# A change to a kernel

A Trainium2 kernel in Tile for eight cores. Each change is traced through the code before it is run; then its result is given, and at the end why.

## The inputs

From the reference program:

~~~python
kernel_name = 'mk_decoder_postln_d1_seqx_r8_7f6edc'
~~~

The reference program's inputs, by name, type and shape, before any split over the cores:

~~~text
x: bfloat16 [8, 256, 128]
ctx_1024: bfloat16 [8, 512, 128]
L0_attn_W_DKV: bfloat16 [128, 32]
L0_attn_W_UK: bfloat16 [32, 128]
L0_attn_W_UV: bfloat16 [32, 128]
L0_attn_W_UQ: bfloat16 [128, 128]
L0_attn_W_O: bfloat16 [128, 128]
L0_xattn_w_q: bfloat16 [128, 128]
L0_xattn_w_k: bfloat16 [128, 128]
L0_xattn_w_v: bfloat16 [128, 128]
L0_xattn_w_o: bfloat16 [128, 128]
L0_ffn_Wg: bfloat16 [128, 8]
L0_ffn_W1: bfloat16 [8, 128, 256]
L0_ffn_W2: bfloat16 [8, 256, 128]
~~~

## The kernel

This version passes the check below.

~~~python
import concourse.bass as bass
import concourse.tile as tile
from concourse import mybir
F32 = mybir.dt.float32
BF = mybir.dt.bfloat16
F16 = mybir.dt.float16
FR = mybir.dt.float32r
ACT = mybir.ActivationFunctionType
OP = mybir.AluOpType
EN = mybir.EngineType
AX = mybir.AxisListType
NH, HD, D, T, TK = 16, 8, 128, 256, 512
NE, HID = 8, 256
SCALE = HD ** -0.5
def input_shard_spec():
    return {
        "x": (("core_a", "core_b", "hbm"), None, None),
        "ctx_1024": (("core_a", "core_b", "hbm"), None, None),
    }
def kernel(tc, ins, outs):
    nc = tc.nc
    x, ctx = ins["x"], ins["ctx_1024"]
    out = outs[0]
    with (
        tc.sbuf_pool(name="const", bufs=1) as cp,
        tc.sbuf_pool(name="work", bufs=2) as wp,
        tc.sbuf_pool(name="pbuf", bufs=4) as pp,
        tc.psum_pool(name="ps_s", bufs=2) as ps_s,
        tc.psum_pool(name="ps_v", bufs=1) as ps_v,
        tc.psum_pool(name="ps_m", bufs=3) as ps_m,
    ):
        def misc(dt=F32):
            return ps_m.tile([128, 512], dt, name="m")
        x3 = cp.tile([128, 2, D], BF, name="x3")
        with tc.manual_schedule(engines={EN.PE, EN.Activation, EN.DVE, EN.Pool}):
            body(tc, nc, ins, x, ctx, x3, cp, wp, pp, ps_s, ps_v, misc)
        every = cp.tile([128, 8, 2, D], BF, name="every")
        with tc.collective(replica_groups=[list(range(8))], shared_outs=[every[:]], sems=1) as cc:
            (recv,) = cc.sems
            n = cc.remote_dma_broadcast_einops(every[:].rearrange("p r t d -> p r (t d)"),
                                               x3[:].rearrange("p t d -> p (t d)"), remote_sem=recv,
                                               repeat="R p f -> S p R f")
            cc.wait_inc(recv, n, acquire=[every[:]])
        nc.sync.dma_start(out=out[:, :, :].rearrange("r (t p) d -> p r t d", p=128), in_=every[:])
def body(tc, nc, ins, x, ctx, x3, cp, wp, pp, ps_s, ps_v, misc):
    def load(q, name, src, shape):
        t = cp.tile(shape, BF, name=name)
        q.dma_start(out=t[:], in_=src)
        return t
    xs = load(nc.sync, "xs", x[0].rearrange("(t p) d -> p t d", p=128), [128, 2, D])
    wdkv = load(nc.scalar, "wdkv", ins["L0_attn_W_DKV"][:, :], [128, 32])
    wuq = load(nc.scalar, "wuq", ins["L0_attn_W_UQ"][:, :], [128, 128])
    uks = ins["L0_attn_W_UK"][:, :].unsqueeze(0).broadcast_to([2, 32, 128])
    wuk = load(nc.sync, "wuk", uks, [64, 128])
    uvs = ins["L0_attn_W_UV"][:, :].unsqueeze(0).broadcast_to([2, 32, 128])
    wuv = load(nc.sync, "wuv", uvs, [64, 128])
    cs = load(nc.sync, "cs", ctx[0].rearrange("(t p) d -> p t d", p=128), [128, 4, D])
    raw = {}
    for nm in ("w_k", "w_v"):
        raw[nm] = load(nc.sync, "raw_" + nm, ins["L0_xattn_" + nm][:, :], [128, 128])
    wo1 = load(nc.sync, "wo1", ins["L0_attn_W_O"][:, :], [128, 128])
    for nm in ("w_q", "w_o"):
        raw[nm] = load(nc.sync, "raw_" + nm, ins["L0_xattn_" + nm][:, :], [128, 128])
    wg = load(nc.sync, "wg", ins["L0_ffn_Wg"][:, :], [128, NE])
    w1 = load(nc.sync, "w1", ins["L0_ffn_W1"].rearrange("e d h -> d e h"), [128, NE, HID])
    w2 = load(nc.sync, "w2", ins["L0_ffn_W2"].rearrange("e (c p) d -> p e c d", p=128), [128, NE, 2, D])
    ones = cp.tile([128, 512], BF, name="ones")
    nc.vector.memset(ones[:], 1.0)
    dummy = cp.tile([128, 1], F32, name="dummy")
    nc.scalar.activation(dummy[:], ones[:, 0:1], ACT.Exp)
    ident = cp.tile([128, 128], BF, name="ident")
    nc.gpsimd.affine_select(out=ident[:], in_=ones[:, 0:128], pattern=[[-1, 128]], base=0,
                            channel_multiplier=1, compare_op=OP.is_equal, fill=0.0)
    warm = ps_v.tile([128, NH, 10], F32, name="pv")
    warmf = warm[:].rearrange("p h d -> p (h d)")
    for i in range(14):
        nc.tensor.matmul(warmf[:, 0:160], lhsT=ones[:, 0:128], rhs=ones[:, 0:160], start=True, stop=True)
    maskn = cp.tile([128, 4, 128], BF, name="maskn")
    nc.vector.memset(maskn[:], 0.0)
    nc.gpsimd.affine_select(out=maskn[:], in_=maskn[:], pattern=[[0, 4], [1, 128]], base=0,
                            channel_multiplier=-1, compare_op=OP.is_ge, fill=-1e30)
    nhalf = cp.tile([128, 1], F32, name="nhalf")
    nc.vector.memset(nhalf[:], -0.5)
    mc = cp.tile([64, 1], F32, name="mc")
    nc.vector.memset(mc[0:32], 0.0)
    nc.vector.memset(mc[32:64], -1.0)
    qb1 = [cp.tile([128, 4, 4, 128], F16, name=f"qb1_{t}") for t in range(2)]
    nc.vector.memset(qb1[0][:], 0.0)
    va1 = cp.tile([128, 2, NH, 10], FR, name="va1")
    nc.vector.tensor_copy(va1[:].rearrange("p t h d -> p (t h) d")[:, :, 8:10],
                          ones[:, 0:1].unsqueeze(2).broadcast_to([128, 2 * NH, 2]))
    mq = cp.tile([128, 1], F32, name="mq")
    mk = cp.tile([128, 1], F32, name="mk")
    idv = ident[:].rearrange("p (g a b d) -> p g a b d", g=4, a=2, b=2)
    nc.vector.tensor_reduce(mq[:], idv[:, :, :, 1], axis=AX.XYZ, op=OP.add, negate=True)
    nc.vector.tensor_reduce(mk[:], idv[:, :, 1].rearrange("p g b d -> p g (b d)"), axis=AX.XY, op=OP.add, negate=True)
    wd2 = cp.tile([128, 2, 32], BF, name="wd2")
    nc.vector.tensor_copy(wd2[:], wdkv[:].unsqueeze(1).broadcast_to([128, 2, 32]))
    xT = cp.tile([128, T], BF, name="xT")
    pt = misc(BF)
    for t in range(2):
        nc.tensor.transpose(pt[:, t * 128:(t + 1) * 128], xs[:, t, :], ident[:])
    nc.vector.tensor_copy(xT[:], pt[:, 0:T])
    def quad(eng, w, name):
        n = w.shape[0]
        wx = cp.tile([n, 512], BF, name=name)
        eng.tensor_copy(wx[:].rearrange("p (h r d) -> p h r d", h=16, r=4),
                        w[:].rearrange("p (h d) -> p h d", d=8).unsqueeze(2).broadcast_to([n, 16, 4, 8]))
        return wx
    wuqx = quad(nc.vector, wuq, "wuqx")
    wukx = quad(nc.gpsimd, wuk, "wukx")
    def split(ps, dst, m, name):
        hi = wp.tile(list(ps.shape), F16, name="hi" + name)
        nc.scalar.copy(hi[:], ps)
        nc.vector.scalar_tensor_tensor(dst, hi[:], m, ps, op0=OP.mult, op1=OP.add)
    pc = misc()
    nc.tensor.matmul(pc[0:64, 0:T], lhsT=wd2[:].rearrange("p r c -> p (r c)"), rhs=xT[:], start=True, stop=True)
    ch = cp.tile([64, T], F16, name="ch")
    q1 = cp.tile([128, 2, 512], F16, name="q1")
    k1 = cp.tile([128, 2, 512], F16, name="k1")
    def proj(dst, w, src):
        for s in range(4):
            nc.tensor.matmul(dst[:, s * 128:(s + 1) * 128], lhsT=w[:, s * 128:(s + 1) * 128], rhs=src, start=True, stop=True)
    def blockdiag(dst, src, engs):
        for g in range(4):
            engs[g].tensor_copy(dst[32 * g:32 * g + 32, :, g, :],
                                src[32 * g:32 * g + 32, :].rearrange("p (s q) -> p s q", s=4))
    pq0 = misc()
    proj(pq0, wuqx, xT[:, 0:128])
    split(pc[0:64, 0:T], ch[:], mc[:], "c")
    split(pq0[:], q1[:, 0], mq[:], "q0")
    pk0 = misc()
    proj(pk0, wukx, ch[:, 0:128])
    pqk = ps_s.tile([128, 2, 512], F32, name="s")
    proj(pqk[:, 0], wukx, ch[:, 128:256])
    proj(pqk[:, 1], wuqx, xT[:, 128:256])
    v, p = nc.vector, nc.gpsimd
    blockdiag(qb1[0], q1[:, 0], [v, v, v, v])
    split(pk0[:], k1[:, 0], mk[:], "k0")
    pv_ = misc()
    for t in range(2):
        nc.tensor.matmul(pv_[:, t * 128:(t + 1) * 128], lhsT=ch[:, t * 128:(t + 1) * 128], rhs=wuv[:],
                         start=True, stop=True)
    def self_unit(t, kt, half):
        def S():
            ps = ps_s.tile([128, 2, 512], F32, name="s")
            pe_mask = t == 0
            if pe_mask:
                for b in range(2):
                    nc.tensor.matmul(ps[:, b], lhsT=ident[:], rhs=maskn[:].rearrange("p s q -> p (s q)"),
                                     start=True, stop=False, skip_group_check=True)
            for b in range(2):
                s = half * 2 + b
                nc.tensor.matmul(ps[:, b], lhsT=k1[:, kt, s * 128:(s + 1) * 128],
                                 rhs=qb1[t][:, s].rearrange("p g q -> p (g q)"),
                                 start=not pe_mask, stop=True, skip_group_check=True)
            return ps
        return dict(S=S, dt=FR, va=va1, kt=kt, h0=8 * half, mask=(t == kt and t == 1))
    k2 = cp.tile([128, TK], F16, name="k2")
    va2 = cp.tile([128, 4, NH, 9], F16, name="va2")
    qb2 = [cp.tile([128, NH, 128], F16, name=f"qb2_{t}") for t in range(2)]
    def cross_unit(t, kt, half):
        def S():
            ps = ps_s.tile([128, 2, 512], F32, name="s")
            for b in range(2):
                h = half * 8 + b * 4
                nc.tensor.matmul(ps[:, b], lhsT=k2[:, kt * 128:(kt + 1) * 128],
                                 rhs=qb2[t][:, h:h + 4].rearrange("p h q -> p (h q)"), start=True, stop=True)
            return ps
        return dict(S=S, dt=BF, va=va2, kt=kt, h0=8 * half, mask=False)
    class Attn:
        def __init__(self, units, nv):
            self.units, self.nv, self.pv, self.ns, self.np, self.ne = units, nv, None, 0, 0, 0
            self.ps, self.pt = {}, {}
        def S(self):
            self.ps[self.ns] = self.units[self.ns]["S"]()
            self.ns += 1
        def E(self):
            i = self.ne
            self.ne += 1
            u = self.units[i]
            pt = pp.tile([128, 8, 128], u["dt"], name="pt")
            ps = self.ps.pop(i)
            nc.scalar.activation(pt[:].rearrange("p h q -> p (h q)"), ps[:].rearrange("p b f -> p (b f)"),
                                 ACT.Exp, scale=SCALE)
            if u["mask"]:
                nc.gpsimd.affine_select(out=pt[:], in_=pt[:], pattern=[[0, 8], [1, 128]], base=0,
                                        channel_multiplier=-1, compare_op=OP.is_ge, fill=0.0)
            self.pt[i] = pt
        def PV(self):
            i = self.np
            self.np += 1
            u = self.units[i]
            if i == 0:
                self.pv = ps_v.tile([128, NH, self.nv], F32, name="pv")
            pt = self.pt.pop(i)
            for j in range(8):
                nc.tensor.matmul(self.pv[:, u["h0"] + j], lhsT=pt[:, j], rhs=u["va"][:, u["kt"], u["h0"] + j],
                                 start=i == 0 and j == 0, stop=i == len(self.units) - 1, skip_group_check=True)
    def layer_norm(y, dst):
        st = wp.tile([128, 6], F32, name="st")
        nc.vector.bn_stats(st[:], y)
        mv = wp.tile([128, 2], F32, name="mv")
        nc.vector.bn_aggr(mv[:], st[:])
        ve = wp.tile([128, 1], F32, name="ve")
        nc.vector.tensor_scalar(ve[:], mv[:, 1:2], 1e-5, None, op0=OP.add)
        rs = wp.tile([128, 1], F32, name="rs")
        nc.gpsimd.tensor_tensor(rs[:], ve[:], nhalf[:], op=OP.pow)
        nc.vector.tensor_scalar(dst, y, mv[:, 0:1], rs[:], op0=OP.subtract, op1=OP.mult)
    identr = cp.tile([128, 128], FR, name="identr")
    identf = cp.tile([128, 128], F32, name="identf")
    identh = cp.tile([128, 128], F16, name="identh")
    wo1r = cp.tile([128, 128], FR, name="wo1r")
    woT = cp.tile([128, 128], FR, name="woT")
    wgf = cp.tile([128, NE], F32, name="wgf")
    wq4 = cp.tile([128, 4, 128], F16, name="wq4")
    x1f = cp.tile([128, 2, D], F32, name="x1f")
    x2f = cp.tile([128, 2, D], F32, name="x2f")
    def attn_out(at, wo, res, idn, dst):
        pv = at.pv
        rc = wp.tile([128, NH], F32, name="rc")
        nc.vector.reciprocal(rc[:], pv[:, :, 8])
        ct = wp.tile([128, NH, 8], FR, name="ct")
        nc.vector.tensor_tensor(ct[:], pv[:, :, 0:8], rc[:].unsqueeze(2).broadcast_to([128, NH, 8]), op=OP.mult)
        py = misc()
        nc.tensor.matmul(py[:, 0:128], lhsT=idn, rhs=res, start=True, stop=False)
        yield
        pt = misc(FR)
        nc.tensor.transpose(pt[:, 0:128], ct[:].rearrange("p h d -> p (h d)"), identr[:])
        ctT = wp.tile([128, 128], FR, name="ctT")
        nc.vector.tensor_copy(ctT[:], pt[:, 0:128])
        yield
        nc.tensor.matmul(py[:, 0:128], lhsT=ctT[:], rhs=wo, start=False, stop=True)
        layer_norm(py[:, 0:128], dst)
        yield
    def cross_q(t):
        pt = misc()
        nc.tensor.transpose(pt[:, 0:128], x1f[:, t], identf[:])
        x1T = wp.tile([128, 128], F16, name="x1T")
        nc.vector.tensor_copy(x1T[:], pt[:, 0:128])
        yield
        pq = misc()
        for s in range(4):
            nc.tensor.matmul(pq[:, s * 128:(s + 1) * 128], lhsT=wq4[:, s], rhs=x1T[:], start=True, stop=True)
        q2 = wp.tile([128, 512], F16, name="q2")
        nc.vector.tensor_copy(q2[:], pq[:])
        for j in range(4):
            nc.vector.tensor_copy(qb2[t][32 * j:32 * j + 32, 4 * j:4 * j + 4, :],
                                  q2[32 * j:32 * j + 32, :].rearrange("p (s q) -> p s q", s=4))
        yield
    def cross_setup():
        nc.vector.tensor_copy(identr[:], ident[:])
        nc.vector.tensor_copy(wo1r[:], wo1[:])
        cxT = cp.tile([128, TK], BF, name="cxT")
        pt = misc(BF)
        for t in range(4):
            nc.tensor.transpose(pt[:, t * 128:(t + 1) * 128], cs[:, t, :], ident[:])
        nc.vector.tensor_copy(cxT[:], pt[:])
        yield
        pw = misc(BF)
        for i, nm in enumerate(("w_k", "w_v", "w_q", "w_o")):
            nc.tensor.transpose(pw[:, i * 128:(i + 1) * 128], raw[nm][:], ident[:])
        wkv = cp.tile([128, 2, 128], BF, name="wkv")
        nc.vector.tensor_copy(wkv[:].rearrange("p a b -> p (a b)"), pw[:, 0:256])
        nc.vector.tensor_copy(woT[:], pw[:, 384:512])
        for i in range(4):
            nc.vector.tensor_copy(wq4[:, i].rearrange("p (j i d) -> p j i d", j=4, i=4)[:, :, i],
                                  pw[:, 256:384].rearrange("p (j i d) -> p j i d", j=4, i=4)[:, :, i])
        yield
        pk = misc()
        nc.tensor.matmul(pk[:], lhsT=wkv[:, 0], rhs=cxT[:], start=True, stop=True)
        nc.scalar.copy(k2[:], pk[:])
        yield
        pv = misc()
        for t in range(4):
            nc.tensor.matmul(pv[:, t * 128:(t + 1) * 128], lhsT=cxT[:, t * 128:(t + 1) * 128], rhs=wkv[:, 1],
                             start=True, stop=True)
        nc.scalar.copy(va2[:, :, :, 0:8], pv[:].rearrange("p (t h d) -> p t h d", t=4, h=NH))
        nc.vector.tensor_copy(identf[:], ident[:])
        nc.vector.tensor_copy(identh[:], ident[:])
        yield
    top2 = cp.tile([128, 8], F32, name="top2")
    def moe(t):
        tail = t == 1
        pt = misc()
        nc.tensor.transpose(pt[:, 0:128], x2f[:, t], identf[:])
        x2T = wp.tile([128, 128], F16, name="x2T")
        x2Tf = wp.tile([128, 128], F32, name="x2Tf")
        if tail:
            nc.scalar.copy(x2T[:], pt[:, 0:128])
        else:
            nc.vector.tensor_copy(x2T[:], pt[:, 0:128])
        nc.vector.tensor_copy(x2Tf[:], pt[:, 0:128])
        yield
        pl = misc()
        nc.tensor.matmul(pl[:, 0:NE], lhsT=x2Tf[:], rhs=wgf[:], start=True, stop=True)
        lg = wp.tile([128, NE], F32, name="lg")
        nc.vector.tensor_copy(lg[:], pl[:, 0:NE])
        top = wp.tile([128, 8], F32, name="top")
        nc.vector.max(top[:], lg[:])
        nm = wp.tile([128, 1], F32, name="nm")
        nc.vector.tensor_scalar(nm[:], top[:, 0:1], -1.0, None, op0=OP.mult)
        ex = wp.tile([128, NE], F32, name="ex")
        z = wp.tile([128, 1], F32, name="z")
        nc.scalar.activation(ex[:], lg[:], ACT.Exp, bias=nm[:], accum_out=z[:])
        nc.vector.tensor_copy(top2[:, 0:2], top[:, 0:2])
        rep = wp.tile([128, 8], F32, name="rep")
        nc.vector.match_replace(rep[:], top2[:], lg[:], 1e30)
        h2 = wp.tile([128, NE, 2, 128], BF, name="h2")
        u = wp.tile([128, NE, 2, 128], BF, name="u")
        def hidden(j):
            ph = misc()
            for e in range(2):
                for c in range(2):
                    nc.tensor.matmul(ph[:, (e * 2 + c) * 128:(e * 2 + c + 1) * 128],
                                     lhsT=w1[:, 2 * j + e, c * 128:(c + 1) * 128], rhs=x2T[:], start=True, stop=True)
            uv = u[:, 2 * j:2 * j + 2].rearrange("p e c t -> p (e c t)")
            hv = h2[:, 2 * j:2 * j + 2].rearrange("p e c t -> p (e c t)")
            if tail and j != 1:
                nc.scalar.activation(uv, ph[:], ACT.Relu)
                nc.vector.tensor_tensor(hv, uv, uv, op=OP.mult)
            else:
                nc.vector.tensor_scalar(uv, ph[:], 0.0, None, op0=OP.max)
                if tail:
                    nc.scalar.activation(hv, uv, ACT.Square)
                else:
                    nc.gpsimd.tensor_tensor(hv, uv, uv, op=OP.mult)
        hidden(0)
        yield
        em = wp.tile([128, NE], F32, name="em")
        s12 = wp.tile([128, 1], F32, name="s12")
        nc.vector.scalar_tensor_tensor(em[:], rep[:], 1e29, ex[:], op0=OP.is_gt, op1=OP.mult, accum_out=s12[:])
        den = wp.tile([128, 1], F32, name="den")
        nc.vector.scalar_tensor_tensor(den[:], z[:], 1e-8, s12[:], op0=OP.mult, op1=OP.add)
        rd = wp.tile([128, 1], F32, name="rd")
        nc.vector.reciprocal(rd[:], den[:])
        ce = wp.tile([128, NE], F32, name="ce")
        nc.vector.tensor_scalar(ce[:], em[:], rd[:], None, op0=OP.mult)
        hidden(1)
        yield
        hidden(2)
        yield
        hidden(3)
        yield
        ys = wp.tile([128, NE, 128], BF, name="ys")
        py = misc()
        nc.tensor.matmul(py[:, 0:128], lhsT=identf[:], rhs=x2f[:, t], start=True, stop=False, skip_group_check=True)
        for b in range(2):
            pe_ = misc()
            for e in range(4):
                for c in range(2):
                    nc.tensor.matmul(pe_[:, e * 128:(e + 1) * 128], lhsT=h2[:, 4 * b + e, c], rhs=w2[:, 4 * b + e, c],
                                     start=e == 0 and c == 0, stop=c == 1, skip_group_check=True)
            if tail and b == 1:
                for e in range(4):
                    nc.scalar.activation(ys[:, 4 + e], pe_[:, e * 128:(e + 1) * 128], ACT.Copy, scale=ce[:, 4 + e:5 + e])
            else:
                nc.vector.tensor_tensor(ys[:, 4 * b:4 * b + 4], pe_[:].rearrange("p (e d) -> p e d", e=4),
                                        ce[:, 4 * b:4 * b + 4].unsqueeze(2).broadcast_to([128, 4, 128]), op=OP.mult)
            yield
        for e in range(NE):
            nc.tensor.matmul(py[:, 0:128], lhsT=ident[:], rhs=ys[:, e], start=False, stop=e == NE - 1,
                             skip_group_check=True)
        layer_norm(py[:, 0:128], x3[:, t])
        yield
    a0 = Attn([self_unit(0, 0, h) for h in range(2)], 10)
    a1 = Attn([self_unit(1, kt, h) for kt in (1, 0) for h in range(2)], 10)
    c0 = Attn([cross_unit(0, kt, h) for kt in range(4) for h in range(2)], 9)
    c1 = Attn([cross_unit(1, kt, h) for kt in range(4) for h in range(2)], 9)
    def chain(*gens):
        for g in gens:
            yield from g
    def step(g, n=1):
        for _ in range(n):
            next(g, None)
    setup = cross_setup()
    a0.S()
    split(pqk[:, 0], k1[:, 1], mk[:], "k1")
    split(pqk[:, 1], q1[:, 1], mq[:], "q1")
    a0.E()
    nc.vector.tensor_copy(va1[:, :, :, 0:8], pv_[:, 0:256].rearrange("p (t h d) -> p t h d", t=2, h=NH))
    nc.vector.memset(qb1[1][:], 0.0)
    blockdiag(qb1[1], q1[:, 1], [v, v, v, v])
    a0.S()
    a0.E()
    step(setup)
    a0.PV()
    a1.S()
    a1.E()
    nc.vector.memset(wq4[:], 0.0)
    nc.vector.memset(va2[:], 1.0)
    for t in range(2):
        nc.gpsimd.memset(qb2[t][:], 0.0)
    a0.PV()
    step(setup)
    out0 = chain(attn_out(a0, wo1r[:], xs[:, 0], ident[:], x1f[:, 0]), cross_q(0))
    a1.S()
    a1.E()
    step(out0)
    step(setup)
    step(out0)
    a1.PV()
    a1.S()
    a1.E()
    step(out0)
    step(setup)
    a1.PV()
    a1.S()
    a1.E()
    step(out0)
    a1.PV()
    step(out0)
    a1.PV()
    nc.vector.memset(top2[:], 3e38)
    nc.vector.tensor_copy(wgf[:], wg[:])
    out1 = chain(attn_out(a1, wo1r[:], xs[:, 1], ident[:], x1f[:, 1]), cross_q(1))
    c0.S()
    for i in range(8):
        c0.E()
        (c0 if i < 7 else c1).S()
        if i:
            c0.PV()
        step(out1)
    out2 = chain(attn_out(c0, woT[:], x1f[:, 0], identf[:], x2f[:, 0]), moe(0))
    for i in range(8):
        c1.E()
        if i == 0:
            c0.PV()
        if i < 7:
            c1.S()
        if i:
            c1.PV()
        step(out2, 2)
    step(out2, 20)
    c1.PV()
    out3 = chain(attn_out(c1, woT[:], x1f[:, 1], identf[:], x2f[:, 1]), moe(1))
    step(out3, 40)
~~~

## The check

Each version is built for the chip and then run in the instruction-level simulator with its race detector on. The run must end, and the outputs must be finite and agree with the reference within bounds. A version can fail by a data race, a semaphore race, a deadlock, NaN or inf, wrong values, a read of memory that it has not written, or a refusal by the build. The simulator fills memory that was never written with NaN and refuses most reads of bytes that still belong to an earlier tile. Tile gives a tile its slot at its first write; tiles of one tag take their slots in the order in which the code first writes them, while other ready work may be reordered; a deadlock over slots is found when the kernel is built. The race detector takes semaphore waits and drains, with what follows from them, as order. Queue order serves between TensorE's matmuls and transposes, except in the row-tile case below; on another engine it does not order a compute instruction's write after an earlier compute instruction's read, whatever the distance. It also counts as data races, when nothing orders them, two engines on one PSUM bank and 32-partition quadrant, reads included; two matmuls from different row tiles of one tiling mode into one bank and quadrant; and two Pool instructions in which different Q7 cores both read or both write the same 16 partitions, the cores being counted from each operand's start partition. A wait on an engine's compute instruction covers its earlier compute instructions. Most reads of SBUF or PSUM bytes last written under another tensor's name are refused, padding included.

## Change 1, to the kernel above

~~~diff
--- before.py
+++ after.py
@@ -26,8 +26,8 @@
         tc.sbuf_pool(name="work", bufs=2) as wp,
         tc.sbuf_pool(name="pbuf", bufs=4) as pp,
         tc.psum_pool(name="ps_s", bufs=2) as ps_s,
-        tc.psum_pool(name="ps_v", bufs=1) as ps_v,
-        tc.psum_pool(name="ps_m", bufs=3) as ps_m,
+        tc.psum_pool(name="ps_v", bufs=2) as ps_v,
+        tc.psum_pool(name="ps_m", bufs=2) as ps_m,
     ):
         def misc(dt=F32):
             return ps_m.tile([128, 512], dt, name="m")
@@ -71,10 +71,11 @@
     ident = cp.tile([128, 128], BF, name="ident")
     nc.gpsimd.affine_select(out=ident[:], in_=ones[:, 0:128], pattern=[[-1, 128]], base=0,
                             channel_multiplier=1, compare_op=OP.is_equal, fill=0.0)
-    warm = ps_v.tile([128, NH, 10], F32, name="pv")
-    warmf = warm[:].rearrange("p h d -> p (h d)")
-    for i in range(14):
-        nc.tensor.matmul(warmf[:, 0:160], lhsT=ones[:, 0:128], rhs=ones[:, 0:160], start=True, stop=True)
+    warm = ps_v.tile([128, 512], F32, name="pv")
+    def heat(n, cols=512):
+        for _ in range(n):
+            nc.tensor.matmul(warm[:, 0:cols], lhsT=ones[:, 0:128], rhs=ones[:, 0:cols], start=True, stop=True)
+    heat(5)
     maskn = cp.tile([128, 4, 128], BF, name="maskn")
     nc.vector.memset(maskn[:], 0.0)
     nc.gpsimd.affine_select(out=maskn[:], in_=maskn[:], pattern=[[0, 4], [1, 128]], base=0,
@@ -86,14 +87,18 @@
     nc.vector.memset(mc[32:64], -1.0)
     qb1 = [cp.tile([128, 4, 4, 128], F16, name=f"qb1_{t}") for t in range(2)]
     nc.vector.memset(qb1[0][:], 0.0)
-    va1 = cp.tile([128, 2, NH, 10], FR, name="va1")
-    nc.vector.tensor_copy(va1[:].rearrange("p t h d -> p (t h) d")[:, :, 8:10],
-                          ones[:, 0:1].unsqueeze(2).broadcast_to([128, 2 * NH, 2]))
+    vz = cp.tile([128, 2, 2, 2, 2, 2, 32], FR, name="vz")
+    zeros = cp.tile([128, 1], BF, name="zeros")
+    nc.vector.memset(zeros[:], 0.0)
     mq = cp.tile([128, 1], F32, name="mq")
     mk = cp.tile([128, 1], F32, name="mk")
     idv = ident[:].rearrange("p (g a b d) -> p g a b d", g=4, a=2, b=2)
     nc.vector.tensor_reduce(mq[:], idv[:, :, :, 1], axis=AX.XYZ, op=OP.add, negate=True)
     nc.vector.tensor_reduce(mk[:], idv[:, :, 1].rearrange("p g b d -> p g (b d)"), axis=AX.XY, op=OP.add, negate=True)
+    k2 = cp.tile([128, TK], F16, name="k2")
+    va2 = cp.tile([128, 4, NH, 9], F16, name="va2")
+    qb2 = [cp.tile([128, NH, 128], F16, name=f"qb2_{t}") for t in range(2)]
+    wq4 = cp.tile([128, 4, 128], F16, name="wq4")
     wd2 = cp.tile([128, 2, 32], BF, name="wd2")
     nc.vector.tensor_copy(wd2[:], wdkv[:].unsqueeze(1).broadcast_to([128, 2, 32]))
     xT = cp.tile([128, T], BF, name="xT")
@@ -121,26 +126,43 @@
     def proj(dst, w, src):
         for s in range(4):
             nc.tensor.matmul(dst[:, s * 128:(s + 1) * 128], lhsT=w[:, s * 128:(s + 1) * 128], rhs=src, start=True, stop=True)
-    def blockdiag(dst, src, engs):
+    def blockdiag(t, half):
         for g in range(4):
-            engs[g].tensor_copy(dst[32 * g:32 * g + 32, :, g, :],
-                                src[32 * g:32 * g + 32, :].rearrange("p (s q) -> p s q", s=4))
+            nc.vector.tensor_copy(qb1[t][32 * g:32 * g + 32, 2 * half:2 * half + 2, g, :],
+                                  q1[32 * g:32 * g + 32, t, half * 256:half * 256 + 256].rearrange(
+                                      "p (s q) -> p s q", s=2))
     pq0 = misc()
     proj(pq0, wuqx, xT[:, 0:128])
     split(pc[0:64, 0:T], ch[:], mc[:], "c")
-    split(pq0[:], q1[:, 0], mq[:], "q0")
+    h0, h1 = slice(0, 256), slice(256, 512)
+    split(pq0[:, h0], q1[:, 0, h0], mq[:], "q")
     pk0 = misc()
     proj(pk0, wukx, ch[:, 0:128])
     pqk = ps_s.tile([128, 2, 512], F32, name="s")
     proj(pqk[:, 0], wukx, ch[:, 128:256])
     proj(pqk[:, 1], wuqx, xT[:, 128:256])
-    v, p = nc.vector, nc.gpsimd
-    blockdiag(qb1[0], q1[:, 0], [v, v, v, v])
-    split(pk0[:], k1[:, 0], mk[:], "k0")
+    split(pk0[:, h0], k1[:, 0, h0], mk[:], "k")
+    blockdiag(0, 0)
+    split(pq0[:, h1], q1[:, 0, h1], mq[:], "q")
+    split(pk0[:, h1], k1[:, 0, h1], mk[:], "k")
+    blockdiag(0, 1)
     pv_ = misc()
     for t in range(2):
         nc.tensor.matmul(pv_[:, t * 128:(t + 1) * 128], lhsT=ch[:, t * 128:(t + 1) * 128], rhs=wuv[:],
                          start=True, stop=True)
+    p = nc.gpsimd
+    p.tensor_copy(vz[:].rearrange("p t h b r c d -> p (t h b r c d)"), zeros[:].broadcast_to([128, 2048 // 2]))
+    for b in range(2):
+        p.tensor_copy(vz[:, :, :, b, 1, b, :].rearrange("p t h d -> p (t h) d"),
+                      ones[:, 0:128].rearrange("p (a d) -> p a d", a=4))
+    p.memset(qb1[1][:], 0.0)
+    identr = cp.tile([128, 128], FR, name="identr")
+    identf = cp.tile([128, 128], F32, name="identf")
+    p.tensor_copy(identf[:], ident[:])
+    p.tensor_copy(identr[:], ident[:])
+    p.memset(wq4[:], 0.0)
+    p.memset(va2[:], 1.0)
+    p.memset(qb2[0][:], 0.0)
     def self_unit(t, kt, half):
         def S():
             ps = ps_s.tile([128, 2, 512], F32, name="s")
@@ -155,10 +177,7 @@
                                  rhs=qb1[t][:, s].rearrange("p g q -> p (g q)"),
                                  start=not pe_mask, stop=True, skip_group_check=True)
             return ps
-        return dict(S=S, dt=FR, va=va1, kt=kt, h0=8 * half, mask=(t == kt and t == 1))
-    k2 = cp.tile([128, TK], F16, name="k2")
-    va2 = cp.tile([128, 4, NH, 9], F16, name="va2")
-    qb2 = [cp.tile([128, NH, 128], F16, name=f"qb2_{t}") for t in range(2)]
+        return dict(S=S, dt=FR, kt=kt, half=half, mask=(t == kt and t == 1))
     def cross_unit(t, kt, half):
         def S():
             ps = ps_s.tile([128, 2, 512], F32, name="s")
@@ -169,8 +188,8 @@
             return ps
         return dict(S=S, dt=BF, va=va2, kt=kt, h0=8 * half, mask=False)
     class Attn:
-        def __init__(self, units, nv):
-            self.units, self.nv, self.pv, self.ns, self.np, self.ne = units, nv, None, 0, 0, 0
+        def __init__(self, units):
+            self.units, self.pv, self.ns, self.np, self.ne = units, None, 0, 0, 0
             self.ps, self.pt = {}, {}
         def S(self):
             self.ps[self.ns] = self.units[self.ns]["S"]()
@@ -191,9 +210,22 @@
             i = self.np
             self.np += 1
             u = self.units[i]
+            pt = self.pt.pop(i)
+            if "half" in u:
+                if i == 0:
+                    self.pv = {}
+                hf = u["half"]
+                first = hf not in self.pv
+                if first:
+                    self.pv[hf] = ps_v.tile([128, 512], F32, name="pv")
+                last = all(w["half"] != hf for w in self.units[i + 1:])
+                for b in range(2):
+                    nc.tensor.matmul(self.pv[hf][:], lhsT=vz[:, u["kt"], hf, b].rearrange("p r c d -> p (r c d)"),
+                                     rhs=pt[:, 4 * b:4 * b + 4].rearrange("p h q -> p (h q)"),
+                                     start=first and b == 0, stop=last and b == 1)
+                return
             if i == 0:
-                self.pv = ps_v.tile([128, NH, self.nv], F32, name="pv")
-            pt = self.pt.pop(i)
+                self.pv = ps_v.tile([128, NH, 9], F32, name="pv")
             for j in range(8):
                 nc.tensor.matmul(self.pv[:, u["h0"] + j], lhsT=pt[:, j], rhs=u["va"][:, u["kt"], u["h0"] + j],
                                  start=i == 0 and j == 0, stop=i == len(self.units) - 1, skip_group_check=True)
@@ -207,15 +239,27 @@
         rs = wp.tile([128, 1], F32, name="rs")
         nc.gpsimd.tensor_tensor(rs[:], ve[:], nhalf[:], op=OP.pow)
         nc.vector.tensor_scalar(dst, y, mv[:, 0:1], rs[:], op0=OP.subtract, op1=OP.mult)
-    identr = cp.tile([128, 128], FR, name="identr")
-    identf = cp.tile([128, 128], F32, name="identf")
-    identh = cp.tile([128, 128], F16, name="identh")
-    wo1r = cp.tile([128, 128], FR, name="wo1r")
     woT = cp.tile([128, 128], FR, name="woT")
     wgf = cp.tile([128, NE], F32, name="wgf")
-    wq4 = cp.tile([128, 4, 128], F16, name="wq4")
     x1f = cp.tile([128, 2, D], F32, name="x1f")
     x2f = cp.tile([128, 2, D], F32, name="x2f")
+    wo1m = cp.tile([128, 4, 128], FR, name="wo1m")
+    def self_norm(pv, ctn, hf):
+        rc = wp.tile([64, 512], F32, name="rcs")
+        nc.vector.reciprocal(rc[:], pv[64:128, :])
+        nc.vector.tensor_tensor(ctn[64 * hf:64 * hf + 64, :], pv[0:64, :], rc[:], op=OP.mult)
+    def self_out(at, t, dst):
+        ctn = wp.tile([128, 512], FR, name="ctn")
+        self_norm(at.pv[0], ctn, 0)
+        yield
+        py = misc()
+        nc.tensor.matmul(py[:, 0:128], lhsT=ident[:], rhs=xs[:, t], start=True, stop=False)
+        self_norm(at.pv[1], ctn, 1)
+        yield
+        for g in range(4):
+            nc.tensor.matmul(py[:, 0:128], lhsT=ctn[:, g * 128:(g + 1) * 128], rhs=wo1m[:, g], start=False, stop=g == 3)
+        layer_norm(py[:, 0:128], dst)
+        yield
     def attn_out(at, wo, res, idn, dst):
         pv = at.pv
         rc = wp.tile([128, NH], F32, name="rc")
@@ -249,8 +293,11 @@
                                   q2[32 * j:32 * j + 32, :].rearrange("p (s q) -> p s q", s=4))
         yield
     def cross_setup():
-        nc.vector.tensor_copy(identr[:], ident[:])
-        nc.vector.tensor_copy(wo1r[:], wo1[:])
+        for g in range(4):
+            m = wp.tile([128, 1], F32, name="gm")
+            nc.vector.tensor_reduce(m[:], ident[:].rearrange("p (s g d) -> p s g d", s=4, g=4)[:, :, g], axis=AX.XY,
+                                    op=OP.add)
+            nc.gpsimd.tensor_scalar(wo1m[:, g], wo1[:], m[:], None, op0=OP.mult)
         cxT = cp.tile([128, TK], BF, name="cxT")
         pt = misc(BF)
         for t in range(4):
@@ -276,8 +323,6 @@
             nc.tensor.matmul(pv[:, t * 128:(t + 1) * 128], lhsT=cxT[:, t * 128:(t + 1) * 128], rhs=wkv[:, 1],
                              start=True, stop=True)
         nc.scalar.copy(va2[:, :, :, 0:8], pv[:].rearrange("p (t h d) -> p t h d", t=4, h=NH))
-        nc.vector.tensor_copy(identf[:], ident[:])
-        nc.vector.tensor_copy(identh[:], ident[:])
         yield
     top2 = cp.tile([128, 8], F32, name="top2")
     def moe(t):
@@ -363,10 +408,10 @@
                              skip_group_check=True)
         layer_norm(py[:, 0:128], x3[:, t])
         yield
-    a0 = Attn([self_unit(0, 0, h) for h in range(2)], 10)
-    a1 = Attn([self_unit(1, kt, h) for kt in (1, 0) for h in range(2)], 10)
-    c0 = Attn([cross_unit(0, kt, h) for kt in range(4) for h in range(2)], 9)
-    c1 = Attn([cross_unit(1, kt, h) for kt in range(4) for h in range(2)], 9)
+    a0 = Attn([self_unit(0, 0, h) for h in range(2)])
+    a1 = Attn([self_unit(1, kt, h) for h in range(2) for kt in (1, 0)])
+    c0 = Attn([cross_unit(0, kt, h) for kt in range(4) for h in range(2)])
+    c1 = Attn([cross_unit(1, kt, h) for kt in range(4) for h in range(2)])
     def chain(*gens):
         for g in gens:
             yield from g
@@ -375,30 +420,27 @@
             next(g, None)
     setup = cross_setup()
     a0.S()
+    a0.E()
     split(pqk[:, 0], k1[:, 1], mk[:], "k1")
     split(pqk[:, 1], q1[:, 1], mq[:], "q1")
-    a0.E()
-    nc.vector.tensor_copy(va1[:, :, :, 0:8], pv_[:, 0:256].rearrange("p (t h d) -> p t h d", t=2, h=NH))
-    nc.vector.memset(qb1[1][:], 0.0)
-    blockdiag(qb1[1], q1[:, 1], [v, v, v, v])
+    for b in range(2):
+        nc.vector.tensor_copy(vz[:, :, :, b, 0, b, :],
+                              pv_[:, 0:256].rearrange("p (t h b d) -> p t h b d", t=2, h=2, b=2)[:, :, :, b])
     a0.S()
     a0.E()
-    step(setup)
+    blockdiag(1, 0)
+    blockdiag(1, 1)
     a0.PV()
     a1.S()
     a1.E()
-    nc.vector.memset(wq4[:], 0.0)
-    nc.vector.memset(va2[:], 1.0)
-    for t in range(2):
-        nc.gpsimd.memset(qb2[t][:], 0.0)
+    step(setup)
     a0.PV()
-    step(setup)
-    out0 = chain(attn_out(a0, wo1r[:], xs[:, 0], ident[:], x1f[:, 0]), cross_q(0))
+    out0 = chain(self_out(a0, 0, x1f[:, 0]), cross_q(0))
     a1.S()
     a1.E()
-    step(out0)
+    nc.gpsimd.memset(qb2[1][:], 0.0)
+    step(out0, 2)
     step(setup)
-    step(out0)
     a1.PV()
     a1.S()
     a1.E()
@@ -409,11 +451,12 @@
     a1.E()
     step(out0)
     a1.PV()
+    step(setup)
     step(out0)
     a1.PV()
     nc.vector.memset(top2[:], 3e38)
     nc.vector.tensor_copy(wgf[:], wg[:])
-    out1 = chain(attn_out(a1, wo1r[:], xs[:, 1], ident[:], x1f[:, 1]), cross_q(1))
+    out1 = chain(self_out(a1, 1, x1f[:, 1]), cross_q(1))
     c0.S()
     for i in range(8):
         c0.E()
~~~

### Trace

1. Hunks in order.
 - Pools: `ps_v` 1→2, `ps_m` 3→2.
 - `warm` becomes [128,512], tag `pv`; `heat(5)`.
 - `va1` goes; `vz` [128,2,2,2,2,2,32] FR and `zeros` come. `k2`, `va2`, `qb2`, `wq4` are created earlier.
 - `blockdiag(t, half)` copies two slices per call. The splits of `pq0` and `pk0` go in halves, tags `hiq`, `hik`.
 - Pool fills `vz`, `qb1[1]`, `identf`, `identr`, `wq4`, `va2`, `qb2[0]`.
 - `self_unit` carries `half`; `PV` gains a branch with one `pv` tile per half.
 - `self_norm`, `self_out` and `wo1m` replace `attn_out` for self attention; `wo1r` and `identh` go.
 - `cross_setup` builds `wo1m` through tag `gm`.
 - Unit order of `a1`, and the schedule at the end, change.

2. PSUM space. `ps_s` is 2 slots of [128,2,512] fp32, 4 KiB, so 4 banks; `ps_v` 2; `ps_m` 2. The sum is 8, and the Trainium skill gives 8 banks of 2 KiB per partition. It fits exactly.

3. Can tag `m` deadlock with two slots? Tiles in first-write order: xT's `pt` takes A; `pc` takes B; `pq0` takes A after `xT` is copied. `pk0` needs B: `split(pc[0:64, 0:T], ch[:], mc[:], "c")` stands before it and is the last reader of `pc`. `pv_` needs A: `split(pq0[:, h1], ...)` precedes it. No split there reads `pv_`, so no circle.

4. Tag `m`, middle. `pt` for `cxT` takes B after the `pk0` splits. `step(out0, 2)` writes `py` into A, since `pv_` was copied to `vz` earlier. `step(setup)` then writes `pw` into B. The next `step(out0)` finishes `py` through `layer_norm`; only then comes `pk`. After it come cross_q's `pt`, setup's `pv`, cross_q's `pq`, each read before its step ends.

5. Tag `m`, end. `attn_out` holds `py` and one `pt`. In `moe`, `pt`, `pl` and each `ph` are read inside their step; then `py` is held while `pe_` for b=0 and b=1 share the other slot, the first read by the `ys` multiply before the second is written. At most two live tiles at any point.

6. Tag `pv`, two slots. `warm` 0; a0 half 0 takes 1; a0 half 1 takes 0, as `warm` is last touched by `heat(5)`. a1 half 0 is written by the first `a1.PV()`, after `step(out0, 2)` has emitted both `self_norm` calls. a1 half 1 comes at the third `a1.PV()`. c0's tile is written at i=1; `step(out1)` at i=0 has already read a1 half 0. c1's tile at i=1 takes a1 half 1's slot, read by out1's second step. No hold-up.

7. Tag `s`. `pqk` 0, first `a0.S()` 1, second `a0.S()` needs one of the two freed. Both `split(pqk...)` come before it; their ACT copies sit behind `a0.E()`, which needs only the first S. That closes.

8. Shapes of `vz`. Elements per partition: 2·2·2·2·2·32 = 1024, and `2048 // 2` is 1024. `vz[:, :, :, b, 1, b, :]` is [128,2,2,32], with t step 512 and h step 256, so `(t h)` merges to [128,4,32]; `ones` as a=4 gives the same. The V copy reads `pv_` as (t h b d), d=32: [128,2,2,32] on both sides.

9. Does the block product give the right heads? `ps[:, b]` holds columns (g q) for heads 8·half+4b+g, so `pt[:, 4 * b:4 * b + 4]` is that group. lhsT `vz[:, kt, hf, b]` has rows r=0, c=b with V of the four heads, and r=1, c=b with ones; c≠b is zero. Output row 32c+8j+d, column block g, is V of head j against P of head g; row 64+32c+anything is the sum for head g of group c. Only b=0 of a half's first unit has `start`, and it writes the whole bank; later ones add. For a1, half 0 runs kt 1 then 0; `last` is true at kt 0. Right.

10. Does `wo1m` select j=g? Row index is s·32+g·8+d; `ident` viewed (s g d) and summed over s, d at g gives 1 exactly on rows of that g. `ctn` rows 64hf+32c+8j+d have s=2hf+c, matching `wo1` rows. The sum over g keeps each head once. The off-diagonal entries are finite (positive denominators), so zero weights remove them.

11. Is `self_norm` legal? `reciprocal(rc[:], pv[64:128, :])` reads PSUM from partition 64 and writes SBUF 0..63; quadrant-aligned starts, 64 partitions. The multiply has one PSUM input and one SBUF input, both starting at 0, output at 0 or 64. The Trainium skill allows at most one PSUM tensor input on VectorE, and its two-quadrant hazard needs two SBUF tensor inputs. Legal as far as stated.

12. Bank sharing between ACT and DVE on `pq0`: the ACT copy of h1 and DVE's multiply-add of h0 read one bank. Is this a conflict? Disjoint columns would not excuse it; both are reads of one tile, and Tile serializes a same-bank pair of two engines within a tensor. The same holds for `pk0`. Closed by that tracking.

13. Writers before reads. `identf`, `identr`, `wq4`, `va2`, `qb2[0]`, `qb1[1]` are filled by Pool before the DVE, ACT or PE uses; `qb2[1]`'s memset precedes out1. `wo1m` is written in setup step 1, used in out0 step 3. `ctn` is written in both halves. `vz` is zeroed, then ones, then V, before the first PV. `wgf`, `top2` are unchanged. No surviving line names `wo1r`, `identh`, `va1` or `v` as removed.

14. Pool. New operands are all in SBUF, none in PSUM, and all start at partition 0 on 128 partitions, so each core stays on its own 16. Pool writes the FR tiles `vz`, `identr` and `wo1m` under dtype FR by `tensor_copy` or `tensor_scalar`. `gm` has two slots for four masks: the third reduce waits for Pool's first multiply, which needs only the first reduce, `wo1` and earlier Pool work, including a1's mask after an exp already fed by `blockdiag(1, ...)`. No circle.

15. Counts. Setup has four steps and four calls; out0 has 3+2 steps and 2+1+1+1 calls; a1 has four S, E and PV each. out1's five steps end at i=4, before `c1.S()` at i=7. SBUF grows by roughly 14 KiB (`vz` 4, `wo1m` 2, `rcs` 4, `ctn` 4), with `va1` and others gone; far from the limit.

16. Weighing: no fault was found. The riskiest access is the new `pv` tile sharing two slots between a0 and a1, closed by `step(out0, 2)` standing before the first `a1.PV()`; next is the partition-shifting reciprocal. The forecast is a pass.

Verdict before the run: it passes the check (chance of passing: 83 in 100).

### Result

The version passed the check.

## Why change 1 passed

A near version read memory that it had not written, or went out of bounds:

~~~text
concourse.bass_interp.WorkerFailure: Worker process crashed during simulation: 1 (exit code 1), 2 (exit code 1), 3 (exit code 1), 4 (exit code 1), 5 (exit code 1), 6 (exit code 1), 7 (exit code 1), 8 (exit code 1)
Worker 1 raised RuntimeError: Attempt to read data for sbuf tensor identf_249 (id: 51) accessed memory that's uninitialized
(The other workers' errors are in this exception's `raised`, and on stderr.)
~~~

From that version to this one:

~~~diff
--- before.py
+++ after.py
@@ -157,4 +157,8 @@
                       ones[:, 0:128].rearrange("p (a d) -> p a d", a=4))
     p.memset(qb1[1][:], 0.0)
+    identr = cp.tile([128, 128], FR, name="identr")
+    identf = cp.tile([128, 128], F32, name="identf")
+    p.tensor_copy(identf[:], ident[:])
+    p.tensor_copy(identr[:], ident[:])
     p.memset(wq4[:], 0.0)
     p.memset(va2[:], 1.0)
@@ -236,7 +240,4 @@
         nc.gpsimd.tensor_tensor(rs[:], ve[:], nhalf[:], op=OP.pow)
         nc.vector.tensor_scalar(dst, y, mv[:, 0:1], rs[:], op0=OP.subtract, op1=OP.mult)
-    identr = cp.tile([128, 128], FR, name="identr")
-    identf = cp.tile([128, 128], F32, name="identf")
-    identh = cp.tile([128, 128], F16, name="identh")
     woT = cp.tile([128, 128], FR, name="woT")
     wgf = cp.tile([128, NE], F32, name="wgf")
@@ -293,5 +294,4 @@
         yield
     def cross_setup():
-        nc.vector.tensor_copy(identr[:], ident[:])
         for g in range(4):
             m = wp.tile([128, 1], F32, name="gm")
@@ -324,6 +324,4 @@
                              start=True, stop=True)
         nc.scalar.copy(va2[:, :, :, 0:8], pv[:].rearrange("p (t h d) -> p t h d", t=4, h=NH))
-        nc.vector.tensor_copy(identf[:], ident[:])
-        nc.vector.tensor_copy(identh[:], ident[:])
         yield
     top2 = cp.tile([128, 8], F32, name="top2")
~~~

The near version broke at `identf`, because the new schedule reorders two generators, `setup` and `out0`, of which in that version the first writes it and the second reads it. After the change, `out0` reaches `cross_q(0)` on its fourth step, where `nc.tensor.transpose(pt[:, 0:128], x1f[:, t], identf[:])` reads `identf`. That step is traced before `setup`'s fourth step, since the last `step(setup)` now follows the `a1.PV()` after it.

The near version has this same order, but its only write of `identf`, `nc.vector.tensor_copy(identf[:], ident[:])`, stood at the end of `cross_setup`'s fourth step. The read therefore came before the write in the code, and Tile had no earlier write to order it after. That matches the message: `identf_249` "accessed memory that's uninitialized". The message names no instruction, but that transpose is the only read of `identf` traced ahead of the write.

The passing version writes `identf` with `p.tensor_copy(identf[:], ident[:])`, traced ahead of every generator step, so each reader has a write to wait for. In the kernel before change 1 the late copy was safe because the fourth `step(setup)` came before the fourth `step(out0)`.

The deciding rule comes from the code and the message: Tile orders a read only after writes traced before it.

The trace in hindsight. The forecast was right. Step 13 decided it: `identf` is "filled by Pool before the DVE, ACT or PE uses". It did not set out that `out0`'s fourth step now precedes `setup`'s fourth, so it closed the main risk by a bare statement; step 4 lists that order without tying it to `identf`. Step 16 put the risk on the `pv` slots instead, which step 6 counts rightly. Recounted and standing: 8 PSUM banks, 1024 elements of `vz`, four `setup` calls, five `out0` calls. The pass settles for the checker the partition-shifting `reciprocal` of step 11 and the shared-bank reads of step 12; neither was run on a chip.

To carry over. When a change reorders calls that step two generators, list for each constant tile the step that writes it and the first step that reads it, in the new order. A write left inside a later step gives Tile nothing to order the read after.
